# A change to a kernel

A Trainium2 kernel in raw Bass. Each change is traced through the code before it is run; then its result is given, and at the end why.

## The inputs

The reference program's inputs, by name, type and shape:

~~~text
x: float32 [8, 100, 1024]
ctx_2048: float32 [8, 722, 1024]
L0_attn_Wq: float32 [1024, 1024]
L0_attn_Wk: float32 [1024, 1024]
L0_attn_Wv: float32 [1024, 2048]
L0_attn_Wg: float32 [1024, 2048]
L0_attn_Wo: float32 [2048, 1024]
L0_attn_g_norm_weight: float32 [256]
L0_xattn_wq: float32 [1024, 2048]
L0_xattn_wk: float32 [1024, 512]
L0_xattn_wv: float32 [1024, 512]
L0_xattn_wo: float32 [2048, 1024]
L0_xattn_wk_ctx: float32 [1024, 512]
L0_xattn_wv_ctx: float32 [1024, 512]
L0_xattn_q_norm_w: float32 [128]
L0_xattn_k_norm_w: float32 [128]
L0_ffn_w_gate: float32 [4096, 1024]
L0_ffn_w_up: float32 [4096, 1024]
L0_ffn_w_down: float32 [1024, 4096]
~~~

## The kernel

This version passes the check below. Parts that the changes do not touch are left out, as marked.

~~~python
from contextlib import ExitStack
import numpy as np
import concourse.bass as bass
from concourse import mybir
F32 = mybir.dt.float32
F32R = mybir.dt.float32r
ALU = mybir.AluOpType
ACT = mybir.ActivationFunctionType
AX = mybir.AxisListType
ds = bass.ds
P = 128
B, T, D = 8, 100, 1024
NT = B * T
# ... lines 14 to 16 left out
QH_N, KV_N, HD = 16, 4, 128
GRP = QH_N // KV_N
CTX = 722
KEYS = CTX + T
# ... lines 21 to 27 left out
KC = -(-KEYS // P)
LASTC = KEYS - (KC - 1) * P
# ... lines 30 to 33 left out
U_V = U_QK + QH_N + KV_N
# ... lines 35 to 40 left out
def weight_stream(c, sp, first_pair, n):
    with sp.Fori(0, n) as i:
# ... lines 43 to 48 left out
def split_hi(c, act, u, loop=0, per4=0):
# ... lines 50 to 52 left out
    act.activation(c.WH[:, u % 2, :], raw_unit(c, u), ACT.Copy).then_inc(c.w_hi, 1)
def split_lo(c, dve, u, loop=0, per4=0):
    dve.wait_ge(c.w_hi, 4 * per4 * loop + (u + 1))
    dve.tensor_tensor(c.WL[:, u % 2, :], raw_unit(c, u), c.WH[:, u % 2, :].bitcast(F32),
                      ALU.subtract).then_inc(c.w_lo, 1)
def halves(ap):
    return ap.rearrange("p (h t) -> p h t", h=2)
def banks2(c, bank, p0=0, p1=P):
    return c.PS[p0:p1, bank:bank + 2, 0:HALF]
def unit_matmuls(c, pe, slot, bank, xh, xl, before_k=None):
    for h in range(2):
        cols = slice(h * HALF, (h + 1) * HALF)
        for k in range(KT):
            if before_k is not None and h == 0:
# ... lines 67 to 69 left out
            out = c.PS[:, bank + h, 0:HALF]
# ... lines 71 to 74 left out
def value_matmuls(c, pe, sweep, bank):
    wh = c.WH[:, sweep, :].rearrange("p (k n) -> p k n", n=256)
    wl = c.WL[:, sweep, :].rearrange("p (k n) -> p k n", n=256)
    for b in range(B):
        out = c.PS[0:T, bank + b // 2, (b % 2) * 256:(b % 2 + 1) * 256]
        for k in range(4):
            xh = c.XH[:, 4 * sweep + k, b * T:(b + 1) * T]
            xl = c.XL[:, 4 * sweep + k, b * T:(b + 1) * T]
            first = sweep == 0 and k == 0 and b % 2 == 0
            pe.matmul(out, xh, wh[:, k, :], start=first, stop=False, skip_group_check=True)
# ... lines 85 to 92 left out
def phase_constants(c, nc):
    with nc.Block() as block:
        @block.sync
        def _(sp):
            for s in range(2):
                sp.dma_start(c.RAW[:, s, :], c.weights[s]).then_inc(c.raw[s], 16)
            for tile, src in ((c.COS, c.cos), (c.SIN, c.sin), (c.ID, c.ident),
# ... lines 100 to 110 left out
def phase_context(c, nc):
    with ExitStack() as ctx:
        sb = lambda name, shape, dt=F32: ctx.enter_context(nc.sbuf_tensor(name, shape, dt))
        sem = lambda name: ctx.enter_context(nc.semaphore(name))
# ... lines 115 to 119 left out
        SQ = sb("CSQ", [P, KV_N, CA])
        RS = sb("CRS", [P, 2, CA])
        KS = sb("KS", [P, 2, KV_N, CA])
        VS = sb("VS", [P, 3, KV_N * HD])
        chunk_in, chunk_hi, chunk_lo = sem("chunk_in"), sem("chunk_hi"), sem("chunk_lo")
        k_raw, k_sq, k_var, k_ln, k_rs, k_out = (sem(n) for n in (
            "k_raw", "k_sq", "k_var", "k_ln", "k_rs", "k_out"))
        v_raw, v_out, v_stored = sem("v_raw"), sem("v_out"), sem("v_stored")
        k_stored = [sem("k_stored0"), sem("k_stored1")]
# ... lines 129 to 131 left out
        with nc.Block() as block:
# ... lines 133 to 141 left out
            def _(sp):
# ... lines 143 to 147 left out
                def store(b, e):
# ... lines 149 to 154 left out
                    for t in range(3):
                        rows = min(P, w - t * P)
                        dst = c.vscr[ds(b, 1), :, 0:rows, 3 * e + t, :]
                        sp.dma_start(dst.rearrange("a v p d -> p (a v) d"),
                                     VS[0:rows, t, :].rearrange("p (v d) -> p v d", v=KV_N)
# ... lines 160 to 168 left out
                with sp.Fori(0, B - 1) as b:
# ... lines 170 to 173 left out
                store(B - 1, 0)
                store(B - 1, 1)
                sp.wait_ge(k_stored[0], 16 * B + 16)
                sp.wait_ge(k_stored[1], 16 * B + 16)
                sp.wait_ge(v_stored, 16 * 6 * B)
            @block.scalar
            def _(act):
                def resident_hi(u):
                    act.wait_ge(c.raw[(u // 2) % 2], 16 * (u // 4 + 1))
                    act.activation(CWH[:, u, :], raw_unit(c, u), ACT.Copy).then_inc(c.w_hi, 1)
                def chunk_split(b, e):
                    w = width[e]
                    act.wait_ge(chunk_in, 32 * b + 16 * (e + 1))
                    act.activation(CH[:, e, :, 0:w], CR[:, :, 0:w], ACT.Copy).then_inc(chunk_hi, 1)
                def body(b, last):
                    for e in range(2):
                        w, n0 = width[e], 4 * e
                        for h in range(KV_N):
                            act.wait_ge(k_raw, 8 * b + (n0 + h + 1))
                            act.activation(SQ[:, h, 0:w], c.PS[:, h, 0:w],
                                           ACT.Square).then_inc(k_sq, 1)
                        if e == 0:
                            chunk_split(b, 1)
                        elif not last:
                            chunk_split(b + 1, 0)
                        for h in range(KV_N):
                            act.wait_ge(k_var, 8 * b + (n0 + h + 1))
                            act.wait_ge(k_out, 8 * b + (n0 + h + 3))
                            rsqrt_from(c, act, RS[:, h % 2, 0:w], c.PS[:, 6 + h % 2, 0:w],
                                       c.EPS6[:], k_ln, 8 * b + (n0 + h + 3)).then_inc(k_rs, 1)
# ... lines 204 to 211 left out
                with act.Fori(0, B - 1) as b:
                    body(b, False)
                body(B - 1, True)
            @block.vector
            def _(dve):
                def resident_lo(u):
                    dve.wait_ge(c.w_hi, u + 1)
                    dve.tensor_tensor(CWL[:, u, :], raw_unit(c, u), CWH[:, u, :].bitcast(F32),
                                      ALU.subtract).then_inc(c.w_lo, 1)
                def chunk_split(b, e):
                    w = width[e]
                    dve.wait_ge(chunk_hi, 2 * b + (e + 1))
                    dve.tensor_tensor(CL[:, e, :, 0:w], CR[:, :, 0:w],
                                      CH[:, e, :, 0:w].bitcast(F32),
                                      ALU.subtract).then_inc(chunk_lo, 1)
                def body(b, last):
                    for e in range(2):
                        w = width[e]
                        if e == 0:
                            chunk_split(b, 1)
                        elif not last:
                            chunk_split(b + 1, 0)
                        def value_out(t):
                            rows = min(P, w - t * P)
                            n = 3 * e + t
                            dve.wait_ge(v_raw, 6 * b + (n + 1))
                            if t == 0 and not (e == 0 and isinstance(b, int) and b == 0):
                                dve.wait_ge(v_stored, 96 * b + 48 * e)
                            dve.tensor_copy(VS[0:rows, t, :],
                                            c.PS[0:rows, 4 + n % 2, :]).then_inc(v_out, 1)
                        def key_out(h):
                            dve.wait_ge(k_rs, 8 * b + (4 * e + h + 1))
                            if h == 0:
                                dve.wait_ge(k_stored[e], 16 * b + 16)
                            dve.scalar_tensor_tensor(
                                out=KS[:, e, h, 0:w], in0=c.PS[:, h, 0:w],
                                scalar=c.NW[:, QH_N:QH_N + 1], in1=RS[:, h % 2, 0:w],
                                op0=ALU.mult, op1=ALU.mult).then_inc(k_out, 1)
                        value_out(0)
                        key_out(0)
                        key_out(1)
                        value_out(1)
                        key_out(2)
                        key_out(3)
                        value_out(2)
# ... lines 257 to 263 left out
                body(0, False)
                with dve.Fori(1, B - 1) as b:
                    body(b, False)
                body(B - 1, True)
            @block.tensor
            def _(pe):
                def keys(b, e, h):
                    w = width[e]
                    pe.wait_ge(k_out, 8 * b + (4 * e + h + 1))
                    out = c.PS[:, h, 0:w]
# ... lines 274 to 279 left out
                def key_variance(b, e, h):
                    pe.wait_ge(k_sq, 8 * b + (4 * e + h + 1))
                    pe.wait_ge(k_ln, 8 * b + (4 * e + h + 1))
                    pe.matmul(c.PS[:, 6 + h % 2, 0:width[e]], c.ONES_HD[:], SQ[:, h, 0:width[e]],
                              start=True, stop=True).then_inc(k_var, 1)
                def values(b, e, t):
# ... lines 286 to 288 left out
                    out = c.PS[0:rows, 4 + n % 2, :]
# ... lines 290 to 297 left out
                with pe.Fori(0, B) as b:
                    for e in range(2):
                        pe.wait_ge(chunk_lo, 2 * b + (e + 2))
                        for h in range(KV_N):
# ... lines 302 to 309 left out
def phase_retention(c, nc):
    with ExitStack() as ctx:
        sb = lambda name, shape, dt=F32: ctx.enter_context(nc.sbuf_tensor(name, shape, dt))
        sem = lambda name: ctx.enter_context(nc.semaphore(name))
# ... lines 314 to 317 left out
        VH, VL = sb("VH", [T, B, RDV], F32R), sb("VL", [T, B, RDV], F32R)
# ... lines 319 to 325 left out
        names = ("x_in", "x_hi", "x_lo", "turned", "roped", "qk_hi", "qk_lo", "v_hi", "v_lo",
                 "s_raw", "s_masked", "s_hi", "s_lo", "gated", "o_raw", "o_sq", "o_var", "o_ln",
                 "o_rs", "o_gated", "o_normed", "o_hi", "o_lo", "wo_raw", "r_added")
        (x_in, x_hi, x_lo, turned, roped, qk_hi, qk_lo, v_hi, v_lo, s_raw, s_masked, s_hi, s_lo,
         gated, o_raw, o_sq, o_var, o_ln, o_rs, o_gated, o_normed, o_hi, o_lo, wo_raw,
         r_added) = (sem("r_" + n) for n in names)
        R, XH, XL = c.R, c.XH, c.XL
        batches = lambda ap: ap.rearrange("p (b t) -> p b t", t=T)
        bank_tokens = lambda p0, p1: c.PS[p0:p1, 0:2, 0:HALF].rearrange(
            "p h (b t) -> p h b t", t=T)
        with nc.Block() as block:
# ... lines 337 to 344 left out
            def _(act):
                act.wait_ge(x_in, 16 * KT)
                for k in range(KT):
                    act.activation(XH[:, k, :], R[:, k, :], ACT.Copy).then_inc(x_hi, 1)
                with act.Fori(0, RH) as i:
                    for n in range(2):
                        split_hi(c, act, U_RET + n + 2, i, 2)
                        act.wait_ge(roped, 2 * i + (n + 1))
                        act.activation(QK[n][0][:], T1[:], ACT.Copy).then_inc(qk_hi, 1)
                    split_hi(c, act, U_RET + 4, i, 2)
                    split_hi(c, act, U_RET + 5, i, 2)
                    act.activation(VH[:].rearrange("p (g b) n -> p g (b n)", b=2),
                                   c.PS[0:T, 4:8, :], ACT.Copy).then_inc(v_hi, 1)
                    act.wait_ge(s_masked, i + 1)
                    act.activation(SH[:], SM[:], ACT.Copy).then_inc(s_hi, 1)
# ... lines 360 to 362 left out
                    act.activation(SQ[:].rearrange("p t (h n) -> p (t h) n", h=2),
                                   c.PS[:, 4:8, 0:HALF], ACT.Square).then_inc(o_sq, 1)
# ... lines 365 to 370 left out
                    for t in range(2):
                        act.wait_ge(o_normed, 2 * i + (t + 1))
                        act.activation(OH[:, t, :], OR[:, t, :], ACT.Copy).then_inc(o_hi, 1)
# ... lines 374 to 376 left out
            def _(dve):
                for k in range(KT):
                    dve.wait_ge(x_hi, k + 1)
                    dve.tensor_tensor(XL[:, k, :], R[:, k, :], XH[:, k, :].bitcast(F32),
                                      ALU.subtract).then_inc(x_lo, 1)
                dve.wait_ge(c.const_in, 112)
                cos = c.COS[:].unsqueeze(1).broadcast_to([P, 4, T])
                def rope(n, i):
                    dve.wait_ge(c.unit_done, 8 * i + (n + 1))
                    for h in range(2):
                        bank = c.PS[:, 2 * n + h, 0:HALF].rearrange("p (b t) -> p b t", t=T)
                        cols = slice(h * HALF, (h + 1) * HALF)
                        t1, t2 = batches(T1[:, cols]), batches(T2[:, cols])
                        dve.tensor_tensor(t1, bank, cos, ALU.mult)
                        for lo in (0, 64):
                            hi = 64 - lo
                            ins = dve.tensor_tensor(
                                t2[lo:lo + 64], bank[hi:hi + 64],
                                c.SIN[lo:lo + 64].unsqueeze(1).broadcast_to([64, 4, T]), ALU.mult)
# ... lines 396 to 399 left out
                    dve.tensor_tensor(QK[n][1][:], T1[:], QK[n][0][:].bitcast(F32),
                                      ALU.subtract).then_inc(qk_lo, 1)
                    dve.wait_ge(qk_lo, 2 * i + (n + 1))
                with dve.Fori(0, RH) as i:
# ... lines 404 to 408 left out
                    dve.wait_ge(v_hi, i + 1)
                    dve.tensor_tensor(VL[:].rearrange("p (g b) n -> p g (b n)", b=2),
                                      c.PS[0:T, 4:8, :],
                                      VH[:].bitcast(F32).rearrange("p (g b) n -> p g (b n)", b=2),
                                      ALU.subtract).then_inc(v_lo, 1)
                    dve.wait_ge(s_raw, i + 1)
                    for h in range(2):
                        decay = DECAY[:, ds(i, 1), :].broadcast_to([T, 4, T])
                        ins = dve.tensor_tensor(
                            batches(SM[:, h * HALF:(h + 1) * HALF]),
                            c.PS[0:T, h, 0:HALF].rearrange("p (b t) -> p b t", t=T), decay,
                            ALU.mult)
                    ins.then_inc(s_masked, 1)
                    dve.wait_ge(s_hi, i + 1)
                    dve.tensor_tensor(SL[:], SM[:], SH[:].bitcast(F32),
                                      ALU.subtract).then_inc(s_lo, 1)
# ... lines 425 to 428 left out
                    dve.tensor_tensor(OR[:].rearrange("p t (h n) -> p (t h) n", h=2),
                                      c.PS[:, 4:8, 0:HALF],
                                      G[:].rearrange("p t (h n) -> p (t h) n", h=2),
                                      ALU.mult).then_inc(o_gated, 1)
                    dve.wait_ge(o_gated, i + 1)
                    dve.wait_ge(o_rs, i + 1)
                    for t in range(2):
                        dve.scalar_tensor_tensor(out=OR[:, t, :], in0=OR[:, t, :],
                                                 scalar=GNW[:, t:t + 1], in1=RS[:], op0=ALU.mult,
                                                 op1=ALU.mult).then_inc(o_normed, 1)
                    for t in range(2):
                        dve.wait_ge(o_hi, 2 * i + (t + 1))
                        dve.tensor_tensor(OL[:, t, :], OR[:, t, :], OH[:, t, :].bitcast(F32),
                                          ALU.subtract).then_inc(o_lo, 1)
# ... lines 443 to 452 left out
            def _(pe):
                def weights(j, i):
                    pe.wait_ge(c.w_lo, 8 * i + (U_RET + j + 1))
                with pe.Fori(0, RH) as i:
# ... lines 457 to 465 left out
                    for b in range(B):
                        out = c.PS[0:T, b // 4, (b % 4) * T:(b % 4 + 1) * T]
# ... lines 468 to 472 left out
                    mm.then_inc(s_raw, 1)
                    weights(4, i)
                    unit_matmuls(c, pe, 0, 2, XH, XL)
                    pe.wait_ge(v_lo, i + 1)
                    pe.wait_ge(s_lo, i + 1)
                    for t in range(2):
                        for b in range(B):
                            out = c.PS[:, 4 + 2 * t + b // 4, (b % 4) * T:(b % 4 + 1) * T]
# ... lines 481 to 490 left out
                    for h in range(2):
                        for t in range(2):
                            mm = pe.matmul(c.PS[:, 2 + h, 0:HALF], c.ONES_DV[:],
# ... lines 494 to 496 left out
                    for n in range(KT):
# ... lines 498 to 508 left out
                        for h in range(2):
                            cols = slice(h * HALF, (h + 1) * HALF)
                            out = c.PS[:, 2 * (n % 4) + h, 0:HALF]
# ... lines 512 to 520 left out
def phase_layernorm(c, nc, name, out_dram=None):
    with ExitStack() as ctx:
        sb = lambda n, shape, dt=F32: ctx.enter_context(nc.sbuf_tensor(name + n, shape, dt))
        sem = lambda n: ctx.enter_context(nc.semaphore(name + n))
        SQ = sb("SQ", [P, KT, NT])
        Y, Z = sb("Y", [P, NT]), sb("Z", [P, NT])
        (mean, centred, squared, var, ln, rs, newton, normed, hi, lo, stored) = (
            sem(n) for n in ("mean", "centred", "squared", "var", "ln", "rs", "newton", "normed",
                             "hi", "lo", "stored"))
        R = c.R
        with nc.Block() as block:
            @block.tensor
            def _(pe):
                for h in range(2):
                    for k in range(KT):
                        mm = pe.matmul(c.PS[:, h, 0:HALF], c.ONES_D[:],
# ... lines 537 to 539 left out
                for k in range(KT):
                    pe.wait_ge(squared, k + 1)
                    for h in range(2):
                        mm = pe.matmul(c.PS[:, 2 + h, 0:HALF], c.ONES_D[:],
# ... lines 544 to 547 left out
            def _(act):
# ... lines 549 to 553 left out
                rsqrt_from(c, act, halves(Y[:]), banks2(c, 2), c.EPS5[:], ln, 1).then_inc(rs, 1)
                if out_dram is None:
                    for k in range(KT):
                        act.wait_ge(normed, k + 1)
                        act.activation(c.XH[:, k, :], R[:, k, :], ACT.Copy).then_inc(hi, 1)
            @block.vector
            def _(dve):
                dve.wait_ge(mean, 1)
                for k in range(KT):
                    dve.tensor_tensor(halves(R[:, k, :]), halves(R[:, k, :]), banks2(c, 0),
                                      ALU.subtract).then_inc(centred, 1)
                dve.wait_ge(rs, 1)
                dve.scalar_tensor_tensor(out=halves(Z[:]), in0=banks2(c, 2), scalar=c.EPS5[:],
                                         in1=halves(Y[:]), op0=ALU.add,
                                         op1=ALU.mult).then_inc(newton, 1)
                dve.wait_ge(newton, 1)
                dve.tensor_tensor(Z[:], Z[:], Y[:], ALU.mult).then_inc(newton, 1)
                dve.wait_ge(newton, 2)
                dve.tensor_scalar(Z[:], Z[:], -0.5, 1.5, ALU.mult, ALU.add).then_inc(newton, 1)
                dve.wait_ge(newton, 3)
                dve.tensor_tensor(Y[:], Y[:], Z[:], ALU.mult).then_inc(newton, 1)
                dve.wait_ge(newton, 4)
                for k in range(KT):
                    dve.tensor_tensor(R[:, k, :], R[:, k, :], Y[:], ALU.mult).then_inc(normed, 1)
                    if out_dram is None:
                        dve.wait_ge(hi, k + 1)
                        dve.tensor_tensor(c.XL[:, k, :], R[:, k, :],
                                          c.XH[:, k, :].bitcast(F32), ALU.subtract)
            @block.sync
            def _(sp):
                if out_dram is not None:
# ... lines 585 to 588 left out
def phase_heads(c, nc):
    HEADS = QH_N + KV_N
    with ExitStack() as ctx:
        sb = lambda n, shape, dt=F32: ctx.enter_context(nc.sbuf_tensor("h_" + n, shape, dt))
        sem = lambda n: ctx.enter_context(nc.semaphore("h_" + n))
        T1, T2 = sb("T1", [P, 2, NT]), sb("T2", [P, NT])
        SQ, RS = sb("SQ", [P, 2, NT]), sb("RS", [P, 2, NT])
        squared, taken, var, ln, rs, roped, out = (sem(n) for n in (
            "squared", "taken", "var", "ln", "rs", "roped", "out"))
        with nc.Block() as block:
            @block.gpsimd
            def _(pool):
                pool.sem_inc(taken, 2)
                pool.sem_inc(ln, 2)
# ... lines 603 to 607 left out
            def _(pe):
                def variance(j, i):
                    pe.wait_ge(squared, 4 * i + (j + 1))
                    pe.wait_ge(ln, 4 * i + (j + 1))
                    for h in range(2):
                        mm = pe.matmul(c.PS[:, 4 + 2 * (j % 2) + h, 0:HALF], c.ONES_HD[:],
# ... lines 614 to 616 left out
                with pe.Fori(0, HEADS // 4) as i:
# ... lines 618 to 625 left out
            def _(act):
                def root(j, i):
                    act.wait_ge(var, 4 * i + (j + 1))
                    act.wait_ge(out, 4 * i + (j + 1))
                    rsqrt_from(c, act, halves(RS[:, j % 2, :]), banks2(c, 4 + 2 * (j % 2)),
                               c.EPS6[:], ln, 4 * i + (j + 3)).then_inc(rs, 1)
                act.preload_act_table_set("natural_log_exp_and_others")
                with act.Fori(0, HEADS // 4) as i:
# ... lines 634 to 641 left out
            def _(dve):
                def finish(j, i):
                    dve.wait_ge(roped, 4 * i + (j + 1))
                    dve.wait_ge(rs, 4 * i + (j + 1))
                    dve.tensor_tensor(c.QX[:, ds(4 * NT * i + j * NT, NT)], T1[:, j % 2, :],
                                      RS[:, j % 2, :], ALU.mult).then_inc(out, 1)
                with dve.Fori(0, HEADS // 4) as i:
                    for j in range(4):
                        split_lo(c, dve, U_QK + j + 2, i, 1)
                        dve.wait_ge(squared, 4 * i + (j + 1))
                        for h in range(2):
                            bank = c.PS[:, 2 * (j % 2) + h, 0:HALF].rearrange(
# ... lines 654 to 657 left out
                            dve.scalar_tensor_tensor(
                                out=t1, in0=bank, scalar=c.NW[:, ds(4 * i + j, 1)],
                                in1=c.COS[:].unsqueeze(1).broadcast_to([P, 4, T]), op0=ALU.mult,
                                op1=ALU.mult)
                            for lo in (0, 64):
                                hi = 64 - lo
                                ins = dve.scalar_tensor_tensor(
                                    out=t2[lo:lo + 64], in0=bank[hi:hi + 64],
                                    scalar=c.NW[lo:lo + 64, ds(4 * i + (HEADS + j), 1)],
                                    in1=c.SIN[lo:lo + 64].unsqueeze(1).broadcast_to([64, 4, T]),
                                    op0=ALU.mult, op1=ALU.mult)
# ... lines 669 to 680 left out
def phase_self_kv(c, nc):
    with ExitStack() as ctx:
        sem = lambda n: ctx.enter_context(nc.semaphore("s_" + n))
        VT = ctx.enter_context(nc.sbuf_tensor("VT", [T, 2, B, 2 * HD], F32))
        copied, stored = sem("copied"), sem("stored")
        with nc.Block() as block:
            @block.sync
            def _(sp):
                for v in range(KV_N):
                    sp.dma_start(c.kscr[:, v, :, CTX:KEYS].rearrange("b p t -> p b t"),
                                 c.QX[:, (QH_N + v) * NT:(QH_N + v + 1) * NT]
# ... lines 692 to 701 left out
                                VT[lo:hi, m, :, v * HD:(v + 1) * HD]).then_inc(stored, 16)
                sp.wait_ge(stored, 16 * (KV_N + 8))
            @block.tensor
            def _(pe):
                for m in range(2):
                    for s in range(2):
                        pe.wait_ge(c.w_lo, U_V + 2 * m + s + 1)
                        value_matmuls(c, pe, s, 4 * m)
            @block.scalar
            def _(act):
                for j in range(4):
                    split_hi(c, act, U_V + j + 2)
            @block.vector
            def _(dve):
                for m in range(2):
                    split_lo(c, dve, U_V + 2 * m + 2)
                    split_lo(c, dve, U_V + 2 * m + 3)
                    dve.wait_ge(c.unit_done, U_V + 2 * m + 2 - U_RET)
                    dve.tensor_copy(VT[:, m].rearrange("p (g b) n -> p g (b n)", b=2),
                                    c.PS[0:T, 4 * m:4 * m + 4, :]).then_inc(copied, 1)
def phase_attention(c, nc):
    with ExitStack() as ctx:
        sb = lambda n, shape, dt=F32: ctx.enter_context(nc.sbuf_tensor("a_" + n, shape, dt))
        sem = lambda n: ctx.enter_context(nc.semaphore("a_" + n))
        GT = GRP * T
        KRAW, VRAW = sb("KRAW", [P, KEYS]), sb("VRAW", [P, KC, HD])
        at = [0]
        def room(*shape):
            n = int(np.prod(shape))
            dims = "abc"[:len(shape)]
            views = [x[:].rearrange("p k t -> p (k t)")[:, at[0]:at[0] + n].rearrange(
                f"p ({' '.join(dims)}) -> p {' '.join(dims)}",
                **dict(zip(dims, shape))) for x in (c.XH, c.XL)]
            at[0] += n
            return views
        KHL = room(2, KEYS)
        VHL = room(2, KC * HD)
        EHL = room(KC, GT)
# ... lines 740 to 757 stand in the diff
            return ap.rearrange("p (h t) -> p h t", h=GRP)
        def after(b, v, last):
            if v + 1 < KV_N:
                return b, v + 1
            return None if last else (b + 1, 0)
        def before(b, v, first):
            if v > 0:
                return b, v - 1
            return None if first else (b - 1, KV_N - 1)
        def chunk_no(b, v, k):
            return KV_N * KC * b, KC * v + k
        def every_batch(eng, body):
            body(0, True, False)
            with eng.Fori(1, B - 1) as b:
                body(b, False, False)
            body(B - 1, False, True)
        with nc.Block() as block:
            @block.gpsimd
            def _(pool):
                pool.memset(VRAW[:], 0.0).then_inc(zeroed, 1)
                pool.sem_inc(k_lo, 1)
                pool.sem_inc(v_lo, 1)
                pool.sem_inc(maxed, 1)
                pool.sem_inc(diag, 2)
                pool.sem_inc(exped, RING)
# ... lines 783 to 795 stand in the diff
                with sp.Fori(0, B) as b:
                    for v in range(KV_N):
                        sp.wait_ge(k_lo, 4 * b + (v + 1))
                        sp.dma_start(KRAW[:], c.kscr[ds(b, 1), v].rearrange("a p t -> (a p) t")
                                     ).then_inc(k_in, 16)
                        sp.wait_ge(v_lo, 4 * b + (v + 1))
                        sp.dma_start(VRAW[:, 0:KC - 1, :], c.vscr[ds(b, 1), v, :, 0:KC - 1, :]
                                     .rearrange("a p k d -> (a p) k d")).then_inc(v_in, 16)
                        sp.dma_start(VRAW[0:LASTC, KC - 1, :],
                                     c.vscr[ds(b, 1), v, 0:LASTC, KC - 1, :]
                                     .rearrange("a p d -> (a p) d")).then_inc(v_in, 16)
            @block.tensor
            def _(pe):
                def maxima_scores(b, v, j):
                    if j == 0:
                        pe.wait_ge(q_hi, 4 * b + (v + 1))
                    pe.wait_ge(maxed, 16 * b + (4 * v + j + 1))
                    q = QHL[0][:, v % 2, j * T:(j + 1) * T]
                    pe.matmul(c.PS[0:T, 0, 0:KEY_A], q, KHL[0][:, v % 2, 0:KEY_A], start=True,
                              stop=True)
                    pe.matmul(c.PS[0:T, 1, 0:KEY_A], q, KHL[0][:, v % 2, KEYS - KEY_A:KEYS],
                              start=True, stop=False, skip_group_check=True)
                    pe.matmul(c.PS[0:T, 1, KEY_A - T:KEY_A], ID4[:, 0:T],
                              MASK[:, SELF_P:SELF_P + T], start=False, stop=True,
                              skip_group_check=True).then_inc(m_raw, 1)
                def scores(b, v, k):
                    n, at = chunk_no(b, v, k)
                    out = c.PS[0:rows[k], 2 + at % RING, 0:GT]
                    kh, kl = (x[:, v % 2, k * P:k * P + rows[k]] for x in KHL)
                    qh, ql = (x[:, v % 2, :] for x in QHL)
                    pe.wait_ge(exped, n + (at + 1))
                    if k == 0:
                        pe.wait_ge(q_lo, 4 * b + (v + 1))
                    pe.matmul(out, kh, qh, start=True, stop=False)
                    pe.matmul(out, kh, ql, start=False, stop=False)
                    pe.matmul(out, kl, qh, start=False, stop=False)
                    if k >= SELF_C:
                        m0 = (k - SELF_C) * P
                        pe.matmul(out, MASK[:, m0:m0 + rows[k]], ID4[:], start=False, stop=False)
                    if k == 0:
                        pe.wait_ge(diag, 16 * b + (4 * v + 4 + 2))
                    pe.matmul(out, NEG[:, 0:rows[k]], DG[:, v % 2, :], start=False,
                              stop=True).then_inc(s_raw, 1)
                def weigh(b, v, k):
                    n, at = chunk_no(b, v, k)
                    pe.wait_ge(e_lo, n + (at + 1 + RING))
                    if k == 0:
                        pe.wait_ge(v_lo, 4 * b + (v + 2))
                        pe.wait_ge(o_out, 4 * b + (v + 1))
                    r = rows[k]
                    vh, vl = (x[0:r, v % 2, k * HD:(k + 1) * HD] for x in VHL)
                    eh, el = (x[0:r, k, :] for x in EHL)
                    out, total = c.PS[:, 6, 0:GT], c.PS[:, 7, 0:GT]
                    pe.matmul(out, vh, eh, start=(k == 0), stop=False)
                    pe.matmul(out, vh, el, start=False, stop=False)
                    pe.matmul(out, vl, eh, start=False, stop=(k == KC - 1))
                    pe.matmul(total, ONE[0:r, :], eh, start=(k == 0), stop=False)
# ... lines 853 to 859 stand in the diff
                        for k in range(KC):
                            scores(b, v, k)
                            for w in WEIGHED_OF_LAST.get(k, ()) if prev is not None else ():
                                weigh(*prev, w)
                            for w in WEIGHED_OF_OWN.get(k, ()):
                                weigh(b, v, w)
                            if k in MAXIMA_AT and nxt is not None:
                                maxima_scores(*nxt, MAXIMA_AT.index(k))
                pe.wait_ge(tables, 4)
                for j in range(GRP):
                    maxima_scores(0, 0, j)
                every_batch(pe, body)
                for k in range(3, KC):
# ... lines 873 to 887 stand in the diff
                    act.wait_ge(s_raw, n + (at + 1))
                    act.wait_ge(e_lo, n + (at + 1))
                    act.activation(E[0:r, at % RING, :], c.PS[0:r, 2 + at % RING, 0:GT], ACT.Exp,
                                   scale=SCALE).then_inc(exped, 1)
                    act.wait_ge(exped, n + (at + 1 + RING))
                    act.wait_ge(weighed, n + (at + 1))
                    act.activation(EHL[0][0:r, k, :], E[0:r, at % RING, :],
                                   ACT.Copy).then_inc(e_hi, 1)
                def inverse(b, v):
                    act.wait_ge(weighed, 28 * b + (KC * v + 2 * KC))
                    act.wait_ge(o_out, 4 * b + (v + 1))
                    act.activation(IV[:], c.PS[:, 7, 0:GT], ACT.Ln).then_inc(ln, 1)
                    act.wait_ge(ln, 4 * b + (v + 1))
                    act.activation(IV[:], IV[:], ACT.Exp, scale=-1.0).then_inc(inverted, 1)
                def body(b, first, last):
                    for v in range(KV_N):
# ... lines 904 to 923 stand in the diff
            def _(dve):
                def keys_lo(b, v):
                    dve.wait_ge(k_hi, 4 * b + (v + 1))
                    dve.tensor_tensor(KHL[1][:, v % 2, :], KRAW[:],
                                      KHL[0][:, v % 2, :].bitcast(F32),
                                      ALU.subtract).then_inc(k_lo, 1)
                    dve.wait_ge(q_hi, 4 * b + (v + 1))
# ... lines 931 to 941 stand in the diff
                    dve.tensor_reduce(MX[:, j % 2:j % 2 + 1], c.PS[0:T, 0:2, 0:KEY_A], AX.XY,
                                      ALU.max).then_inc(maxed, 1)
                def exponentials_lo(b, v, k):
                    n, at = chunk_no(b, v, k)
                    r = rows[k]
                    dve.wait_ge(e_hi, n + (at + 1))
                    dve.tensor_tensor(EHL[1][0:r, k, :], E[0:r, at % RING, :],
                                      EHL[0][0:r, k, :].bitcast(F32),
# ... lines 950 to 974 stand in the diff
    with ExitStack() as ctx:
        sem = lambda n: ctx.enter_context(nc.semaphore("w_" + n))
        x_hi, x_lo, added = sem("x_hi"), sem("x_lo"), sem("added")
        qx = c.QX[:].rearrange("p (h n) -> p h n", n=NT)
        with nc.Block() as block:
            @block.gpsimd
            def _(pool):
                pool.sem_inc(added, 4)
            @block.sync
            def _(sp):
                weight_stream(c, sp, U_WO // 2 + 2, 4)
            @block.tensor
            def _(pe):
                for g in range(2):
                    with pe.Fori(0, 2) as q:
                        for j in range(4):
                            pe.wait_ge(added, 4 * q + (8 * g + j + 1))
                            pe.wait_ge(c.w_lo, 4 * q + (U_WO + 8 * g + j + 1))
                            unit_matmuls(c, pe, j % 2, 2 * j, c.XH, c.XL,
                                         (lambda k: pe.wait_ge(x_lo, 8 * g + k + 1))
                                         if j == 0 else None)
            @block.scalar
            def _(act):
                for g in range(2):
                    if g == 1:
                        act.wait_ge(c.unit_done, U_WO + 8 - U_RET)
                    for k in range(KT):
                        act.activation(c.XH[:, k, :], qx[:, 8 * g + k, :],
                                       ACT.Copy).then_inc(x_hi, 1)
                    with act.Fori(0, 2) as q:
                        for j in range(4):
                            split_hi(c, act, U_WO + 8 * g + j + 2, q, 1)
            @block.vector
            def _(dve):
                for g in range(2):
                    for k in range(KT):
                        dve.wait_ge(x_hi, 8 * g + k + 1)
                        dve.tensor_tensor(c.XL[:, k, :], qx[:, 8 * g + k, :],
                                          c.XH[:, k, :].bitcast(F32),
                                          ALU.subtract).then_inc(x_lo, 1)
                    with dve.Fori(0, 2) as q:
# ... lines 1016 to 1022 left out
def phase_ffn(c, nc):
    PER = 24
    with ExitStack() as ctx:
        sb = lambda n, shape, dt=F32: ctx.enter_context(nc.sbuf_tensor("f_" + n, shape, dt))
        sem = lambda n: ctx.enter_context(nc.semaphore("f_" + n))
        HH, HL = sb("HH", [P, KT, NT], F32R), sb("HL", [P, KT, NT], F32R)
        G, HF = sb("G", [P, NT]), sb("HF", [P, NT])
        gated, freed, h_hi, h_lo = (sem(n) for n in ("gated", "freed", "h_hi", "h_lo"))
        with nc.Block() as block:
# ... lines 1032 to 1040 left out
            def _(pe):
# ... lines 1042 to 1045 left out
                with pe.Fori(0, CHUNKS) as t:
                    with pe.Fori(0, 4) as m:
                        for j in range(4):
                            unit(t, m, j, 0, c.XH, c.XL)
                    with pe.Fori(0, 2) as m:
# ... lines 1051 to 1055 left out
            def _(act):
                with act.Fori(0, CHUNKS) as t:
                    for m in range(4):
                        for e in range(2):
# ... lines 1060 to 1064 left out
                            act.activation(HH[:, 2 * m + e, :], HF[:],
                                           ACT.Copy).then_inc(h_hi, 1)
                    with act.Fori(0, 2) as m:
# ... lines 1068 to 1070 left out
            def _(dve):
                with dve.Fori(0, CHUNKS) as t:
                    with dve.Fori(0, 4) as m:
                        for e in range(2):
# ... lines 1075 to 1079 left out
                            dve.tensor_tensor(halves(HF[:]), banks2(c, 4 * e + 2),
                                              halves(G[:]), ALU.mult).then_inc(freed, 2)
                            dve.wait_ge(h_hi, 8 * t + 2 * m + (e + 1))
                            dve.tensor_tensor(
                                HL[:, ds(2 * m + e, 1), :].rearrange("p a t -> p (a t)"), HF[:],
                                HH[:, ds(2 * m + e, 1), :].rearrange("p a t -> p (a t)")
                                .bitcast(F32), ALU.subtract).then_inc(h_lo, 1)
                            dve.wait_ge(h_lo, 8 * t + 2 * m + (e + 1))
                    with dve.Fori(0, 2) as m:
# ... lines 1089 to 1096 left out
def split_ahead_hi(c, act, j, t, m, off):
# ... lines 1098 to 1100 left out
    act.activation(c.WH[:, u % 2, :], raw_unit(c, u), ACT.Copy).then_inc(c.w_hi, 1)
def split_ahead_lo(c, dve, j, t, m, off):
    u = U_FFN + off + j + 2
    dve.wait_ge(c.w_hi, 24 * t + 4 * m + (u + 1))
    dve.tensor_tensor(c.WL[:, u % 2, :], raw_unit(c, u), c.WH[:, u % 2, :].bitcast(F32),
                      ALU.subtract).then_inc(c.w_lo, 1)
def decoder_layer(nc, c):
    with ExitStack() as ctx:
        sb = lambda n, shape, dt=F32: ctx.enter_context(nc.sbuf_tensor(n, shape, dt))
        sem = lambda n: ctx.enter_context(nc.semaphore(n))
        c.PS = ctx.enter_context(nc.psum_tensor("PS", [P, 8, 512], F32))
# ... lines 1112 to 1114 left out
        c.ID = sb("ID", [P, P])
        c.CMASK = sb("CMASK", [T, SELF_P + T])
        c.NW = sb("NW", [P, 2 * (QH_N + KV_N)])
# ... lines 1118 to 1120 left out
        c.raw = [sem("raw0"), sem("raw1")]
        c.w_hi, c.w_lo, c.unit_done = sem("w_hi"), sem("w_lo"), sem("unit_done")
        c.const_in = sem("const_in")
# ... lines 1124 to 1126 left out
        c.XH, c.XL = sb("XH", [P, KT, NT], F32R), sb("XL", [P, KT, NT], F32R)
        phase_retention(c, nc)
        phase_layernorm(c, nc, "n1_")
        with ExitStack() as attention:
            c.QX = attention.enter_context(nc.sbuf_tensor("QX", [P, (QH_N + KV_N) * NT], F32))
# ... lines 1132 to 1156 left out
def _pack_weights(a):
# ... lines 1158 to 1164 left out
    put(*(_unit(a["L0_xattn_wk_ctx"], v * HD) for v in range(KV_N)))
    put(_values(a["L0_xattn_wv_ctx"], 0, KV_N * HD))
# ... lines 1167 to 1172 left out
    put(*(_unit(a["L0_xattn_wq"], h * HD) for h in range(QH_N)))
    put(*(_unit(a["L0_xattn_wk"], v * HD) for v in range(KV_N)))
# ... lines 1175 to 1183 left out
def kernel(**inputs):
# ... lines 1185 to 1189 left out
    arrays = {
        "weights": _pack_weights(a),
        "x": np.ascontiguousarray(a["x"].reshape(NT, KT, P).transpose(2, 1, 0)),
        "context": np.ascontiguousarray(
            a["ctx_2048"].reshape(B, CTX, KT, P).transpose(0, 3, 2, 1)),
        "gnw": np.ascontiguousarray(a["L0_attn_g_norm_weight"].reshape(2, P).T),
        "nw": np.stack([qw] * QH_N + [kw] * KV_N + [turn(qw)] * QH_N + [turn(kw)] * KV_N, 1),
# ... lines 1197 to 1204 left out
    c.kscr = nc.dram_tensor("keys_scratch", (B, KV_N, P, KEYS), F32, kind="Internal").ap()
    c.vscr = nc.dram_tensor("values_scratch", (B, KV_N, P, KC, HD), F32, kind="Internal").ap()
    decoder_layer(nc, c)
    r = run_bass_kernel_spmd(nc, [{k + "_dram": v for k, v in arrays.items()}], core_ids=[0])
    return r.results[0]["out_dram"].transpose(2, 1, 0).reshape(B, T, D)
~~~

## The check

Each version is built for the chip and then run in the instruction-level simulator with its race detector on. The run must end, and the outputs must be finite and agree with the reference within bounds. A version can fail by a data race, a semaphore race, a deadlock, NaN or inf, wrong values, a read of memory that it has not written, or a refusal by the build. The simulator fills memory that was never written with NaN and refuses most reads of bytes that still belong to an earlier tile. The race detector takes semaphore waits and drains, with what follows from them, as order. Queue order serves between TensorE's matmuls and transposes, except in the row-tile case below; on another engine it does not order a compute instruction's write after an earlier compute instruction's read, whatever the distance. It also counts as data races, when nothing orders them, two engines on one PSUM bank and 32-partition quadrant, reads included; two matmuls from different row tiles of one tiling mode into one bank and quadrant; and two Pool instructions in which different Q7 cores both read or both write the same 16 partitions, the cores being counted from each operand's start partition. A wait on an engine's compute instruction covers its earlier compute instructions. Most reads of SBUF or PSUM bytes last written under another tensor's name are refused, padding included.

## Change 1, to the kernel above

~~~diff
--- before.py
+++ after.py
@@ -740,18 +740,20 @@
         QHL = [sb("QH", [P, 2, GT], F32R), sb("QL", [P, 2, GT], F32R)]
         E = sb("E", [P, RING, GT])
         MX = sb("MX", [T, 2])
-        DG, IV = sb("DG", [T, 2, GT], F32R), sb("IV", [P, GT])
+        DG = sb("DG", [T, 2, GT], F32R)
+        IV, CV = sb("IV", [P, GT]), sb("CV", [P, GT])
         MASK, ID4 = sb("MASK", [T, SELF_P + T], F32R), sb("ID4", [T, GT], F32R)
         NEG, ONE = sb("NEG", [T, P], F32R), sb("ONE", [P, P], F32R)
         (k_in, v_in, tables, k_hi, k_lo, v_hi, v_lo, q_hi, q_lo, m_raw, maxed, diag, s_raw,
-         exped, e_hi, e_lo, weighed, ln, inverted, o_out, zeroed) = (sem(n) for n in (
+         exped, e_hi, e_lo, weighed, ln, inverted, newton, o_out, zeroed) = (sem(n) for n in (
              "k_in", "v_in", "tables", "k_hi", "k_lo", "v_hi", "v_lo", "q_hi", "q_lo", "m_raw",
              "maxed", "diag", "s_raw", "exped", "e_hi", "e_lo", "weighed", "ln", "inverted",
-             "o_out", "zeroed"))
+             "newton", "o_out", "zeroed"))
         SCALE = float(HD) ** -0.5
         qx = c.QX[:].rearrange("p (h n) -> p h n", n=NT)
         rows = [P] * (KC - 1) + [LASTC]
         MAXIMA_AT = (1, 2, 4, 5)
+        KEYS_AT = 3
         def query_view(b, v):
             return qx[:, GRP * v:GRP * (v + 1), ds(b * T, T)]
         def heads(ap):
@@ -783,13 +785,44 @@
                 pool.sem_inc(e_lo, RING)
                 pool.sem_inc(weighed, KC)
                 pool.sem_inc(o_out, 1)
-                with pool.Fori(0, B) as b:
-                    for m in range(QH_N):
-                        v, j = m // GRP, m % GRP
-                        pool.wait_ge(maxed, 16 * b + (m + 2))
-                        pool.tensor_tensor(DG[:, v % 2, j * T:(j + 1) * T], c.ID[0:T, 0:T],
-                                           MX[:, m % 2:m % 2 + 1].broadcast_to([T, T]),
-                                           ALU.mult).then_inc(diag, 1)
+                def split_hi_parts(b, v):
+                    n = KV_N * KC * b + KC * v
+                    pool.wait_ge(k_in, 64 * b + 16 * (v + 1))
+                    if not (isinstance(b, int) and b == 0 and v < 2):
+                        pool.wait_ge(s_raw, n - KC)
+                    pool.wait_ge(zeroed, 1)
+                    pool.tensor_copy(KHL[0][:, v % 2, :], KRAW[:]).then_inc(k_hi, 1)
+                    pool.tensor_copy(heads(QHL[0][:, v % 2, :]),
+                                     query_view(b, v)).then_inc(q_hi, 1)
+                def split_values(b, v):
+                    pool.wait_ge(v_in, 128 * b + 32 * (v + 1))
+                    if not (isinstance(b, int) and b == 0 and v < 2):
+                        pool.wait_ge(weighed, KV_N * KC * b + KC * v)
+                    pool.wait_ge(zeroed, 1)
+                    pool.tensor_copy(VHL[0][:, v % 2, :], VRAW[:].rearrange("p k d -> p (k d)")
+                                     ).then_inc(v_hi, 1)
+                    pool.wait_ge(v_hi, 4 * b + (v + 1))
+                    pool.tensor_tensor(VHL[1][:, v % 2, :], VRAW[:].rearrange("p k d -> p (k d)"),
+                                       VHL[0][:, v % 2, :].bitcast(F32),
+                                       ALU.subtract).then_inc(v_lo, 1)
+                def diagonal(b, v, j):
+                    pool.wait_ge(maxed, 16 * b + (4 * v + j + 2))
+                    pool.tensor_tensor(DG[:, v % 2, j * T:(j + 1) * T], c.ID[0:T, 0:T],
+                                       MX[:, j % 2:j % 2 + 1].broadcast_to([T, T]),
+                                       ALU.mult).then_inc(diag, 1)
+                def body(b, first, last):
+                    for v in range(KV_N):
+                        if (nxt := after(b, v, last)) is not None:
+                            split_hi_parts(*nxt)
+                            for j in range(GRP):
+                                diagonal(*nxt, j)
+                                if j == 1:
+                                    split_values(*nxt)
+                split_hi_parts(0, 0)
+                split_values(0, 0)
+                for j in range(GRP):
+                    diagonal(0, 0, j)
+                every_batch(pool, body)
             @block.sync
             def _(sp):
                 sp.wait_ge(zeroed, 1)
@@ -853,7 +886,7 @@
                     pe.matmul(total, ONE[0:r, :], el, start=False,
                               stop=(k == KC - 1)).then_inc(weighed, 1)
                 WEIGHED_OF_LAST = {0: (3, 4), 1: (5,), 2: (6,)}
-                WEIGHED_OF_OWN = {4: (0,), 5: (1,), 6: (2,)}
+                WEIGHED_OF_OWN = {5: (0, 1), 6: (2,)}
                 def body(b, first, last):
                     for v in range(KV_N):
                         nxt, prev = after(b, v, last), before(b, v, first)
@@ -873,15 +906,6 @@
                     weigh(B - 1, KV_N - 1, k)
             @block.scalar
             def _(act):
-                def keys_hi(b, v):
-                    act.wait_ge(k_in, 64 * b + 16 * (v + 1))
-                    act.activation(KHL[0][:, v % 2, :], KRAW[:], ACT.Copy).then_inc(k_hi, 1)
-                    act.activation(heads(QHL[0][:, v % 2, :]), query_view(b, v),
-                                   ACT.Copy).then_inc(q_hi, 1)
-                def values_hi(b, v):
-                    act.wait_ge(v_in, 128 * b + 32 * (v + 1))
-                    act.activation(VHL[0][:, v % 2, :], VRAW[:].rearrange("p k d -> p (k d)"),
-                                   ACT.Copy).then_inc(v_hi, 1)
                 def exponentials(b, v, k):
                     n, at = chunk_no(b, v, k)
                     r = rows[k]
@@ -904,20 +928,14 @@
                         nxt, prev = after(b, v, last), before(b, v, first)
                         for k in range(KC):
                             exponentials(b, v, k)
-                            if k == 0 and nxt is not None:
-                                keys_hi(*nxt)
                             if k == 2 and prev is not None:
                                 inverse(*prev)
-                            if k == 6 and nxt is not None:
-                                values_hi(*nxt)
                 act.preload_act_table_set("natural_log_exp_and_others")
                 act.activation(MASK[:], c.CMASK[:], ACT.Copy).then_inc(tables, 1)
                 act.activation(heads(ID4[:]), c.ID[0:T, 0:T].unsqueeze(1)
                                .broadcast_to([T, GRP, T]), ACT.Copy).then_inc(tables, 1)
                 act.activation(NEG[:], c.ONES[0:T, :], ACT.Copy, scale=-1.0).then_inc(tables, 1)
                 act.activation(ONE[:], c.ONES[:], ACT.Copy).then_inc(tables, 1)
-                keys_hi(0, 0)
-                values_hi(0, 0)
                 every_batch(act, body)
                 inverse(B - 1, KV_N - 1)
             @block.vector
@@ -931,11 +949,6 @@
                     dve.tensor_tensor(heads(QHL[1][:, v % 2, :]), query_view(b, v),
                                       heads(QHL[0][:, v % 2, :].bitcast(F32)),
                                       ALU.subtract).then_inc(q_lo, 1)
-                def values_lo(b, v):
-                    dve.wait_ge(v_hi, 4 * b + (v + 1))
-                    dve.tensor_tensor(VHL[1][:, v % 2, :], VRAW[:].rearrange("p k d -> p (k d)"),
-                                      VHL[0][:, v % 2, :].bitcast(F32),
-                                      ALU.subtract).then_inc(v_lo, 1)
                 def maximum(b, v, j):
                     dve.wait_ge(m_raw, 16 * b + (4 * v + j + 1))
                     dve.wait_ge(diag, 16 * b + (4 * v + j + 1))
@@ -950,25 +963,28 @@
                                       ALU.subtract).then_inc(e_lo, 1)
                 def output(b, v):
                     dve.wait_ge(inverted, 4 * b + (v + 1))
-                    dve.tensor_tensor(query_view(b, v), heads(c.PS[:, 6, 0:GT]), heads(IV[:]),
-                                      ALU.mult).then_inc(o_out, 1)
+                    dve.tensor_tensor(CV[:], c.PS[:, 7, 0:GT], IV[:], ALU.mult).then_inc(newton, 1)
+                    dve.wait_ge(newton, 8 * b + (2 * v + 1))
+                    dve.scalar_tensor_tensor(out=CV[:], in0=CV[:], scalar=2.0, in1=IV[:],
+                                             op0=ALU.subtract, op1=ALU.mult).then_inc(newton, 1)
+                    dve.wait_ge(newton, 8 * b + (2 * v + 2))
+                    dve.scalar_tensor_tensor(out=query_view(b, v), in0=heads(c.PS[:, 6, 0:GT]),
+                                             scalar=-1.0, in1=heads(CV[:]), op0=ALU.mult,
+                                             op1=ALU.mult).then_inc(o_out, 1)
                 def body(b, first, last):
                     for v in range(KV_N):
                         nxt, prev = after(b, v, last), before(b, v, first)
                         for k in range(KC):
                             if k in MAXIMA_AT and nxt is not None:
                                 maximum(*nxt, MAXIMA_AT.index(k))
-                            exponentials_lo(b, v, k)
-                            if k == 3 and nxt is not None:
-                                keys_lo(*nxt)
                             if k == 2 and prev is not None:
                                 output(*prev)
-                            if k == 6 and nxt is not None:
-                                values_lo(*nxt)
+                            exponentials_lo(b, v, k)
+                            if k == KEYS_AT and nxt is not None:
+                                keys_lo(*nxt)
                 keys_lo(0, 0)
                 for j in range(GRP):
                     maximum(0, 0, j)
-                values_lo(0, 0)
                 every_batch(dve, body)
                 output(B - 1, KV_N - 1)
 def phase_attention_out(c, nc):
~~~

### Trace

1. The hunks, in order.
- Allocations: adds `CV` [128, 400] fp32, the semaphore `newton` and `KEYS_AT = 3`.
- Pool block: takes over the copies into `KHL[0]`, `QHL[0]`, `VHL[0]` and the subtraction into `VHL[1]`. It increments `k_hi`, `q_hi`, `v_hi`, `v_lo`, and waits on `k_in`, `v_in`, `s_raw`, `weighed`, `zeroed`. `diagonal` is re-sequenced under `every_batch`.
- PE: `weigh(b, v, 0)` moves from k = 4 to k = 5.
- ACT: `keys_hi` and `values_hi` and their calls go.
- DVE: `values_lo` goes. `output` becomes three instructions that read banks 7 and 6, `IV` and `CV`, and it moves ahead of `exponentials_lo` at k = 2.

2. Numbers. KEYS = 822, KC = 7, LASTC = 54, GT = 400. Write g = 4b + v (0 to 31), slot g % 2. Starting values: `k_lo` 1, `v_lo` 1, `maxed` 1, `diag` 2, `weighed` 7, `o_out` 1, `exped` and `e_lo` RING. The line that sets RING is left out.

3. Waits that leave with the removed blocks. `keys_hi` held `k_in`, `values_hi` held `v_in`, `values_lo` held `v_hi`. All three reappear on Pool with the same counts: 16(g+1), 32(g+1), g+1. ACT's position in its loop also ordered those writes after PE's reads of the slot; steps 4 and 5 test the replacements.

4. Can `split_hi_parts(g)` overwrite slot g % 2 while group g−2 still reads it? The wait is `pool.wait_ge(s_raw, n - KC)`, with n = 7g.
- g = 0, 1: skipped, first use of each slot.
- g = 2: 7, all scores of group 0. g = 4 (b = 1, v = 0): 21, groups 0 to 2. g = 31: 210, groups 0 to 29.
- `maxima_scores(g−2)` precedes `scores(g−2)` on PE. The Trainium skill, "TensorE: Matmul & The Clock Gate", states that matmuls end in program order.
- DVE's read of `KHL[0]` in `keys_lo(g−2)` is behind `k_lo` → `sp.wait_ge(k_lo, 4 * b + (v + 1))` → `k_in`.
- DVE's read of `QHL[0]` is behind `pe.wait_ge(q_lo, ...)` in `scores(g−2, 0)`, hence behind `s_raw`.
- `KRAW` is refilled after `k_lo`, which follows `dve.wait_ge(k_hi, ...)`, so Pool's read has finished.
- `maxima_scores` waits only on `q_hi`; that instruction comes after the `KHL[0]` copy, and a wait on a compute instruction covers earlier compute instructions of the engine.
Every reader is accounted for.

5. Can `split_values(g)` overwrite `VHL` early? The wait is `weighed` ≥ 7g, that is 7(g−1) increments from PE. PE weighs in chunk order: own 0, 1 at k = 5, own 2 at k = 6, then 3, 4, 5, 6 at k = 0, 0, 1, 2 of the next group. At g = 2 the value 14 means group 0 complete; at g = 31, 217 means groups 0 to 29. The subtraction reads `VHL[0]` behind `pool.wait_ge(v_hi, 4 * b + (v + 1))`. Pool's own read of `VHL[0]` in group g−2, and its reads of `VRAW`, lie behind `v_lo` → SP → `v_in`. Rows 54 to 127 of chunk 6 come from the memset, behind `pool.wait_ge(zeroed, 1)`. PE reads after `v_lo` ≥ g+2, which is 1 plus g+1 subtractions. The counts match.

6. Pool against Pool. The Trainium skill, "GPSIMD Engine Reference", warns that consecutive Pool instructions are no barrier between cores. Every Pool operand here (`KRAW`, `KHL`, `QHL`, `qx`, `VRAW`, `VHL`, `DG`, `ID`, `MX`) starts at partition 0, so core k keeps partitions 16k to 16k+15 throughout. No two cores meet on the same partitions.

7. `diagonal(g, j)` waits `maxed` ≥ 4g + j + 2, equal to the old 16b + m + 2 with m = 4v + j, and the order (0,0), (0,1), … is the same. `diag` ends at 2 + 128; `scores(31, 0)` needs 112 + 18 = 130. The write to `DG` slot g % 2 follows `maxima_scores(g, j)`, which PE runs after `scores(g−2)`.

8. `QX`. Pool reads `query_view(g)` before `q_hi`; `output(g)` writes it after `inverted`, which depends on scores that followed `q_hi`. While Pool reads group g+1, DVE writes group g−1: other heads or other columns.

9. Does the new DVE read of bank 7 collide? ACT's `Ln` reads bank 7, then `act.wait_ge(ln, ...)`, then `Exp` increments `inverted`, on which `output` waits. PE's last write to banks 6 and 7 is behind `weighed` ≥ 7g + 14 in `inverse`. PE's next write, `weigh(g+1, 0)`, waits `o_out` ≥ g+2, the third instruction of `output(g)`, which covers the first. Each instruction takes one PSUM input. The bank has one engine at a time.

10. `CV`. It is written by the first instruction before any read. `newton` waits are 2g+1 and 2g+2: 1, 2 at g = 0; 63, 64 at g = 31. The rewrite in `output(g+1)` against the read in `output(g)`: `inverse(g+1)` waits `o_out` ≥ g+2, then increments `inverted`. The same line protects `IV`.

11. Values. With S the total and O the sum: CV = S·IV, then (CV − 2)·IV, then (O·−1)·CV = O·IV·(2 − S·IV). That is one Newton step for 1/S, with the right sign.

12. Can a wait cycle form? Start: SP loads K and V on the initial `k_lo`, `v_lo`; Pool splits both; PE, DVE and Pool alternate `m_raw`, `maxed`, `diag` for j = 0 to 3. For the body of group g:
- `split_hi_parts(g+1)` needs `s_raw` ≥ 7g and `keys_lo(g)`, both from group g−1; `diagonal(g, 3)` stands before it on Pool.
- PE k = 1 needs that `q_hi`; before it stand weighs of g−1 only.
- DVE k = 2: `maximum(g+1, 1)`, then `output(g−1)`. ACT's `exponentials(g, 2)` needs `e_lo` of chunk at − RING, earlier than (g, 2) for RING ≥ 1, and `inverse` needs `weigh(g−1, 6)` at PE k = 2.
- `split_values(g+1)` needs that same weigh and `v_in`, which SP issues after `v_lo` of group g.
- `maximum(g+1, 2)` and `(g+1, 3)` need diagonals 0 and 1, which precede `split_values`.
- PE k = 5 needs `o_out` of g−1 and `e_lo` of (g, 1), both from DVE k ≤ 2.
The last group has no `nxt`, and Pool has finished by then. Each wait points backwards.

13. Legality and space. No Pool operand lies in PSUM. Pool already writes F32R into `DG` by `tensor_tensor`, which supports the subtraction only. On a Pool `tensor_copy` into F32R, on a register-indexed Pool input, and on an immediate scalar in `scalar_tensor_tensor`, the Trainium skill does not say; these stay open. `CV` adds 1,600 bytes per partition; the total cannot be formed.

14. Weighing. The printed lines show no unordered access, no count mismatch and no cycle. What remains is a possible refusal or rounding difference for the Pool copies into F32R, which nothing printed establishes. The riskiest new access is Pool's overwrite of `KHL[0]` and `QHL[0]`, closed by `pool.wait_ge(s_raw, n - KC)`; next is DVE's read of bank 7, closed by `pe.wait_ge(o_out, 4 * b + (v + 1))`. The version is expected to pass.

Verdict before the run: it passes the check (chance of passing: 77 in 100).

### Result

The version passed the check.

## Why change 1 passed

A near version failed with a data race:

~~~text
RaceCondition: Single-core race (core 0)
WRITE(XH) without proper synchronization with prior op READ(XH) which is PE instruction #8831, but this WRITE is only synchronized with PE instructions through #8829.
Prior Instruction I-3815 :  PE Matmult out=[dt.float32@PS_set+1024:[[4096, 54], [1, 400]]] in=[dt.float32r@a_QL_set:[[800, 128], [1, 400]], dt.float32r@XH_set+768:[[6400, 128], [1, 54]]] start_tensor_calc=False stop_tensor_calc=False tile_size=(128, 64) tile_position=(0, 0) 
Current Instruction I-3191 :  PL TensorCopy wait:S[a_k_in]>=80 out=[dt.float32r@XH_set:[[6400, 128], [1, 822]]] in=[dt.float32@a_KRAW_set:[[822, 128], [1, 822]]]  update:S[a_k_hi]++1
~~~

From that version to this one:

~~~diff
--- before.py
+++ after.py
@@ -789,6 +789,7 @@
                     n = KV_N * KC * b + KC * v
                     pool.wait_ge(k_in, 64 * b + 16 * (v + 1))
-                    if not (isinstance(b, int) and v < 2):
+                    if not (isinstance(b, int) and b == 0 and v < 2):
                         pool.wait_ge(s_raw, n - KC)
+                    pool.wait_ge(zeroed, 1)
                     pool.tensor_copy(KHL[0][:, v % 2, :], KRAW[:]).then_inc(k_hi, 1)
                     pool.tensor_copy(heads(QHL[0][:, v % 2, :]),
@@ -796,6 +797,7 @@
                 def split_values(b, v):
                     pool.wait_ge(v_in, 128 * b + 32 * (v + 1))
-                    if not (isinstance(b, int) and v < 2):
+                    if not (isinstance(b, int) and b == 0 and v < 2):
                         pool.wait_ge(weighed, KV_N * KC * b + KC * v)
+                    pool.wait_ge(zeroed, 1)
                     pool.tensor_copy(VHL[0][:, v % 2, :], VRAW[:].rearrange("p k d -> p (k d)")
                                      ).then_inc(v_hi, 1)
~~~

The weakest place is Pool's rewrite of key slot `v % 2` in `split_hi_parts`. In the earlier kernel ACT wrote it after `exponentials(b, v, 0)`, whose `s_raw` wait covered PE's reads. Now `pool.wait_ge(s_raw, n - KC)` does that, skipped only for `b == 0 and v < 2`.

The near version skipped it for any Python-int `b` with `v < 2`. `body(0, True, False)` ends with `after` returning (1, 0), an int, so that group lost the wait. The message fits: the copy waits `a_k_in>=80` = 64 + 16 and writes 822 columns at offset 0 of `XH`, slot 0. The prior read is 54 columns at +768 with `QL`: `pe.matmul(out, kh, ql, ...)` for k = 6, likely of group (0, 2). Pool's order reached only #8829, likely the `maxima_scores` at k = 5, through `m_raw`, `maxed` and `diagonal`.

With `b == 0` added, the wait is 28 − 7 = 21, all scores of groups 0 to 2. The near version also skipped the wait at (7, 1), in `body(B - 1, False, True)`; the message does not show that call. The message does not involve the added `zeroed` wait.

The rule is the message's: a write needs semaphore order after another engine's read. The Trainium skill, "Trainium Architecture — The Big Picture", likewise states that engines synchronize only through semaphores. The pass is a simulator result.

On a chip. No chip run of this version is shown, and a pass in the simulator leaves that open.

The trace in hindsight. Step 4 decided it: it computed 21 for b = 1, v = 0, the trip on which the near version raced, and step 14 named that wait.

Two phrases are false, neither affecting the outcome. Step 4, "`maxima_scores` waits only on `q_hi`": it also waits on `maxed`. Step 9, "Each instruction takes one PSUM input": the second reads `CV` and `IV`, so the counts are 1, 0, 1.

Step 12 rested on the left-out `RING`, and step 13 could not form the space total. The pass settles step 13's doubts for build and simulator: Pool's `tensor_copy` into F32R, its register-indexed input, the immediate scalars and the space for `CV` were accepted.

To carry over. When a buffer's writer moves to another engine and its new wait is skipped under a Python test such as `isinstance(b, int)`, list every call where the test holds, including peeled trips that pass `b + 1` as an int, and confirm that each skipped wait is a first use of the slot.
